# A change to a kernel

A Trainium2 kernel in Tile. Each change is traced through the code before it is run; then its result is given, and at the end why.

## The inputs

The reference program's inputs, by name, type and shape:

~~~text
x: float32 [2708, 128]
adj: float32 [2708, 2708]
L0_gnn_W: float32 [128, 128]
L1_gnn_msg_w: float32 [128, 256]
L1_gnn_msg_b: float32 [128]
L1_gnn_upd_w: float32 [128, 256]
L1_gnn_upd_b: float32 [128]
L1_gnn_ln_w: float32 [128]
L1_gnn_ln_b: float32 [128]
~~~

## The kernel

This version passes the check below.

~~~python
from contextlib import ExitStack
import numpy as np
import concourse.bass as bass
import concourse.tile as tile
from concourse import mybir
from concourse.masks import make_identity
from concourse._compat import with_exitstack
F32 = mybir.dt.float32
U32 = mybir.dt.uint32
BF16 = mybir.dt.bfloat16
I32 = mybir.dt.int32
AF = mybir.ActivationFunctionType
OP = mybir.AluOpType
AX = mybir.AxisListType
P = 128
BALL_EPS = 1e-5
MIN_NORM = 1e-15
DEN_EPS = 1e-10
LN_EPS = 1e-5
MAGIC = 1597463007.0
FAR = 6.103033
BREAKS = (11, 18)
CHUNKS = [(0, 16), (16, 22)]
GROUPS = [(0, 8), (8, 6), (14, 4), (18, 2), (20, 2)]
EARLY = 8
SPLIT = 16
RING = 7
def group_of(b):
    if b == 0:
        return [
            [(0, 1, 8), (1, 2, 8)],
            [(2, 4, 8), (4, 6, 4), (6, 8, 4)],
            [(8, 10, 4), (10, 12, 4), (12, 14, 4), (14, 16, 4)],
            [(16, 19, 4), (19, 22, 4)],
        ]
    s = [4, 2, 2, 1] if b == 1 else [2, 1, 1, 1] if b < 9 else [1] * 4
    return [[(0, 4, s[0]), (4, 8, s[1]), (8, 16, s[2]), (16, 22, s[3])]]
TILES = [6, 6, 5, 3, 8, 7, 5, 5, 4, 4, 4, 4, 4, 3, 3, 4, 3, 3, 3, 3, 3, 3, 3, 2, 1]
LATE = [0, 0, 0, 3, 2, 3, 2, 2, 1, 1, 2, 2, 2, 1, 1, 2, 1, 1, 2, 1, 2, 2, 2, 1, 1]
SPAN = 8192.0
def lists():
    out, t, c = [], 0, 0
    for b in range(22):
        for groups in group_of(b):
            n, late = TILES[len(out)], LATE[len(out)]
            wa = 8 * sum(g[2] for g in groups if g[0] < SPLIT)
            wb = 8 * sum(g[2] for g in groups if g[0] >= SPLIT)
            wa, wb = wa + 8 * (wa > 0), wb + 8 * (wb > 0)
            out.append((b, groups, c, wa, wb, t, n, late))
            t += n
            c += wa + wb
    return out, t, c
@with_exitstack
def hyperbolic_then_message_kernel(
    ctx: ExitStack,
    tc: tile.TileContext,
    adj: bass.AP,
    adj_t: bass.AP,
    x_nm: bass.AP,
    x_t: bass.AP,
    pack: bass.AP,
    table: bass.AP,
    out: bass.AP,
):
    nc = tc.nc
    N, D = adj.shape[0], P
    assert N % 2 == 0
    NB = (N + P - 1) // P
    NP = NB * P
    rows = [min(P, N - b * P) for b in range(NB)]
    full = NB if rows[-1] == P else NB - 1
    LISTS, NT, NC = lists()
    CMAX = max(v[3] + v[4] for v in LISTS)
    NL = len(LISTS)
    TMAX = max(TILES)
    const = ctx.enter_context(tc.tile_pool(name="const", bufs=1))
    big = ctx.enter_context(tc.tile_pool(name="big", bufs=1))
    sc = ctx.enter_context(tc.tile_pool(name="sc", bufs=1))
    ps = ctx.enter_context(tc.tile_pool(name="ps", bufs=2, space=bass.MemoryType.PSUM))
    pk = const.tile([P, pack.shape[1]], F32, name="pk")
    nc.scalar.dma_start(pk, pack)
    w0_sb, wT, rowvec, o = pk[:, :D], pk[:, D : 5 * D].rearrange("p (i d) -> p i d", d=D), {}, 5 * D
    for name in ("ub", "lw", "lb", "mbr"):
        rowvec[name] = pk[:, o : o + D]
        o += D
    mb, dg = pk[:, o : o + 1], pk[:, o + 1 : o + 1 + NB]
    xT = big.tile([P, NP], F32, name="xT")
    x_sb = big.tile([P, NB, D], F32, name="x_sb")
    for q, (to, of) in enumerate(((xT, x_t), (x_sb.rearrange("p b d -> p (b d)"), x_nm))):
        for h in range(2):
            s = slice(h * NP // 2, (h + 1) * NP // 2)
            nc.sync.dma_start(to[:, s], of[:, s])
    ident = const.tile([P, P], F32, name="ident")
    make_identity(nc, ident)
    ones = const.tile([P, P], F32, name="ones")
    nc.gpsimd.memset(ones, 1.0)
    nhalf = const.tile([P, 1], F32, name="nhalf")
    nc.gpsimd.memset(nhalf, -0.5)
    ones_b = const.tile([P, P], BF16, name="ones_b")
    nc.gpsimd.memset(ones_b, 1.0)
    tri = const.tile([P, P], BF16, name="tri")
    nc.gpsimd.affine_select(
        tri, ones_b, pattern=[[1, P]], compare_op=OP.is_gt, fill=0.0, base=0, channel_multiplier=-1
    )
    loose = dict(allow_small_or_imprecise_dtypes=True)
    iota = const.tile([P, TMAX * P], F32, name="iota")
    nc.gpsimd.iota(iota, pattern=[[1, TMAX * P]], base=0, channel_multiplier=0, **loose)
    iotaN = const.tile([P, P], F32, name="iotaN")
    nc.gpsimd.tensor_scalar(iotaN, iota[:, :P], float(N), 1.0, op0=OP.mult, op1=OP.add)
    nc.gpsimd.tensor_scalar_add(iota, iota, 0.5)
    place = const.tile([P, TMAX], F32, name="place")
    nc.gpsimd.iota(place, pattern=[[P, TMAX]], base=1, channel_multiplier=1, **loose)
    nc.gpsimd.tensor_scalar(place, place, SPAN, float(SPLIT * P), op0=OP.mult, op1=OP.add)
    zs = []
    for i in range(2):
        z = const.tile([P, CMAX + 1], F32, name=f"z{i}")
        nc.gpsimd.iota(z[:, 0:1], pattern=[[0, 1]], base=0, channel_multiplier=1, **loose)
        nc.gpsimd.tensor_scalar(z[:, 0:1], z[:, 0:1], float(N), 1.0, op0=OP.mult, op1=OP.add)
        zs.append(z)
    key = const.tile([P, SPLIT], I32, name="key")
    nc.gpsimd.iota(key, pattern=[[-1, SPLIT]], base=127 + 23, channel_multiplier=0)
    nc.vector.tensor_scalar(key, key, 23, None, op0=OP.logical_shift_left)
    kd = const.tile([P, SPLIT, P], BF16, name="kd")
    nc.gpsimd.affine_select(
        kd,
        key.bitcast(F32).unsqueeze(2).to_broadcast([P, SPLIT, P]),
        pattern=[[0, SPLIT], [-1, P]],
        compare_op=OP.is_equal,
        fill=0.0,
        base=0,
        channel_multiplier=1,
    )
    mrow = const.tile([1, 4, P], BF16, name="mrow")
    nc.gpsimd.iota(mrow, pattern=[[0, 4], [-1, P]], base=P, channel_multiplier=0, **loose)
    R = big.tile([P, NT, P], F32, name="R")
    J = const.tile([P, NT], U32, name="J")
    V = const.tile([P, NT], F32, name="V")
    rid = const.tile([P, NT], F32, name="rid")
    top = const.tile([P, NC], F32, name="top")
    limit = const.tile([P, NT], F32, name="limit")
    nc.gpsimd.memset(limit, N - 1.0)
    for _, _, _, wa, wb, t0, n, late in LISTS:
        if n > late:
            nc.gpsimd.memset(limit[:, t0 : t0 + n - late], SPLIT * P - 1.0)
    deg = const.tile([P, NL, 3], F32, name="deg")
    nc.gpsimd.memset(deg, 0.0)
    oe = const.tile([P, NL, 2], F32, name="oe")
    signs = const.tile([P, NB], F32, name="signs")
    poss = const.tile([P, NL], F32, name="poss")
    cap = const.tile([P, NL], F32, name="cap")
    least = const.tile([P, NL], F32, name="least")
    for l, (_, _, _, wa, wb, _, n, late) in enumerate(LISTS):
        nc.gpsimd.memset(cap[:, l : l + 1], float(n * P))
        nc.gpsimd.memset(least[:, l : l + 1], float((n - late) * P if wa and wb else 0))
    of_block = {b: [l for l, v in enumerate(LISTS) if v[0] == b] for b in range(NB)}
    def gather(o, src, at):
        nc.gpsimd.indirect_dma_start(
            out=o, out_offset=None, in_=src, in_offset=bass.IndirectOffsetOnAxis(ap=at, axis=0)
        )
    mx = big.tile([P, NB, D], F32, name="mx")
    y = big.tile([P, NB, D + 2], F32, name="y")
    nom = big.tile([P, NB, D + 2], F32, name="nom")
    def bank(name, bufs=2):
        return ps.tile([P, 512], F32, name=name, bufs=bufs)
    def flat(t):
        return t.rearrange("p b d -> p (b d)")
    def wide(t, n):
        return t.unsqueeze(1).to_broadcast([P, n, D])
    count = [0]
    def cols(n):
        count[0] += 1
        return sc.tile([P, n], F32, name=f"c{count[0]}")
    def rsqrt(v, n, pool=None):
        if pool is None:
            h, t, o = cols(n).bitcast(I32), cols(n), cols(n)
        else:
            h = pool.tile([P, n], I32, name="rh")
            t = pool.tile([P, n], F32, name="rt")
            o = pool.tile([P, n], F32, name="ro")
        nc.vector.tensor_scalar(h, v.bitcast(I32), 1, None, op0=OP.arith_shift_right)
        nc.vector.tensor_scalar(o.bitcast(I32), h, -1.0, MAGIC, op0=OP.mult, op1=OP.add)
        for _ in range(3):
            nc.vector.tensor_mul(t, o, o)
            nc.vector.scalar_tensor_tensor(t, t, -0.5, v, op0=OP.mult, op1=OP.mult)
            nc.vector.scalar_tensor_tensor(o, t, 1.5, o, op0=OP.add, op1=OP.mult)
        return o
    def root(ss, n):
        a, o = cols(n), cols(n)
        nc.vector.tensor_scalar_max(a, ss, MIN_NORM * MIN_NORM)
        q = rsqrt(a, n)
        nc.vector.tensor_mul(o, a, q)
        return o, q
    def artanh(v, n):
        z, zz, p, a, b = (cols(n) for _ in range(5))
        nc.vector.tensor_scalar_min(z, v, 1.0 - BALL_EPS)
        nc.vector.tensor_scalar(a, z, -1.0, 1.0, op0=OP.mult, op1=OP.add)
        nc.vector.reciprocal(a, a)
        nc.vector.scalar_tensor_tensor(b, z, 1.0, a, op0=OP.add, op1=OP.mult)
        nc.scalar.activation(b, b, AF.Ln)
        nc.vector.tensor_mul(zz, z, z)
        nc.vector.tensor_scalar_mul(p, zz, 1.0 / 15)
        for k in (13, 11, 9, 7, 5, 3):
            nc.vector.scalar_tensor_tensor(p, p, 1.0 / k, zz, op0=OP.add, op1=OP.mult)
        nc.vector.scalar_tensor_tensor(p, p, 1.0, z, op0=OP.add, op1=OP.mult)
        nc.vector.scalar_tensor_tensor(p, z, 0.25, p, op0=OP.is_lt, op1=OP.mult)
        nc.vector.scalar_tensor_tensor(a, z, 0.25, b, op0=OP.is_ge, op1=OP.mult)
        nc.vector.scalar_tensor_tensor(p, a, 0.5, p, op0=OP.mult, op1=OP.add)
        return p
    def touch(func, after):
        nc.scalar.activation(cols(1), after[:, 0:1], func)
    stream = ctx.enter_context(tc.tile_pool(name="stream", bufs=2))
    small = ctx.enter_context(tc.tile_pool(name="small", bufs=2))
    edge = ctx.enter_context(tc.tile_pool(name="edge", bufs=2))
    fin = ctx.enter_context(tc.tile_pool(name="fin", bufs=2))
    ss_x, ss_m = cols(NB), cols(NB)
    touch(AF.Ln, ones)
    quads = [(g, min(4, NB - g)) for g in range(0, NB, 4)]
    for g, n in quads:
        mp = bank("kx")
        for k in range(n):
            s = slice((g + k) * P, (g + k + 1) * P)
            nc.tensor.matmul(mp[:, k * P : (k + 1) * P], lhsT=xT[:, s], rhs=w0_sb, start=True, stop=True)
        setup = nc.scalar.copy(flat(mx[:, g : g + n, :]), mp[:, : n * P])
        t = small.tile([P, 4, D], F32, name="work", bufs=3)
        nc.vector.tensor_mul(t[:, :n, :], mx[:, g : g + n, :], mx[:, g : g + n, :])
        nc.vector.tensor_reduce(ss_m[:, g : g + n], t[:, :n, :], axis=AX.X, op=OP.add)
    for b in range(NB):
        t = small.tile([P, D], F32, name="junk")
        setup = nc.scalar.activation(t, x_sb[:, b, :], AF.Square, accum_out=ss_x[:, b : b + 1])
    xn, xq = root(ss_x, NB)
    ax = artanh(xn, NB)
    nc.vector.tensor_mul(ax, ax, xq)
    touch(AF.Tanh, ax)
    mxn, mxq = root(ss_m, NB)
    a, th, u, v, c = (cols(NB) for _ in range(5))
    nc.vector.tensor_mul(a, ax, mxn)
    nc.scalar.activation(u, a, AF.Exp, scale=-2.0)
    nc.scalar.activation(th, a, AF.Tanh)
    nc.vector.tensor_scalar_add(v, u, 1.0)
    nc.vector.reciprocal(v, v)
    nc.vector.tensor_mul(v, v, v)
    nc.vector.scalar_tensor_tensor(v, u, 4.0, v, op0=OP.mult, op1=OP.mult)
    nc.vector.tensor_scalar_max(v, v, BALL_EPS)
    nc.vector.reciprocal(v, v)
    nc.vector.tensor_mul(c, th, mxq)
    nc.vector.scalar_tensor_tensor(c, v, 2.0, c, op0=OP.mult, op1=OP.mult)
    nc.vector.memset(y[:, :, D + 1 : D + 2], 1.0)
    nc.vector.tensor_scalar(y[:, :, D], v, 2.0, -1.0, op0=OP.mult, op1=OP.add)
    for g, n in quads:
        nc.vector.tensor_mul(
            y[:, g : g + n, :D], mx[:, g : g + n, :], c[:, g : g + n].unsqueeze(2).to_broadcast([P, n, D])
        )
    ss, ssp = cols(NB), cols(NB)
    def layer0(b):
        aT = stream.tile([P, NB, P], F32, name="aT")
        nc.sync.dma_start(aT, adj_t[b])
        sgn = stream.tile([P, NB, P], BF16, name="sgn", bufs=1)
        nc.scalar.activation(sgn, aT, AF.Sign, accum_out=signs[:, b : b + 1])
        op = bank("mp")
        for j in range(NB):
            if j in BREAKS:
                yield
            nc.tensor.matmul(
                op[:, : D + 2], lhsT=aT[:, j, :], rhs=y[:, j, :], start=(j == 0), stop=(j == NB - 1)
            )
        nc.vector.scalar_tensor_tensor(
            nom[:, b, :], y[:, b, :], dg[:, b : b + 1], op[:, : D + 2], op0=OP.mult, op1=OP.add
        )
        v, t = nom[:, b, :D], small.tile([P, D], F32, name="junk")
        nc.scalar.activation(t, v, AF.Square, accum_out=ss[:, b : b + 1])
        t = small.tile([P, D], F32, name="junk_p", bufs=1)
        nc.vector.scalar_tensor_tensor(
            t, v, 0.0, v, op0=OP.max, op1=OP.mult, accum_out=ssp[:, b : b + 1]
        )
        yield sgn
    def keys(l, sgn):
        b, groups, c0, wa, wb, *_ = LISTS[l]
        w = len(groups) * P
        kp = bank("kx")
        nc.tensor.matmul(
            kp[:, :w], lhsT=ones_b[0:1, :], rhs=mrow.rearrange("p g m -> p (g m)")[:, :w], start=True, stop=False
        )
        for i, (j0, j1, _) in enumerate(groups):
            for j in range(j0, j1):
                q = j if j0 < SPLIT else j - SPLIT + 10
                nc.tensor.matmul(
                    kp[:, i * P : (i + 1) * P], lhsT=sgn[:, j, :], rhs=kd[:, q, :], start=False,
                    stop=(i == len(groups) - 1 and j == j1 - 1),
                )
        c = c0 + 8 * (wa > 0)
        for i, (_, _, S) in enumerate(groups):
            seg = kp[:, i * P : (i + 1) * P].rearrange("p (m s) -> p s m", s=S)
            for s in range(S):
                nc.vector.max(top[:, c : c + 8], seg[:, s, :])
                c += 8
        t = small.tile([P, 4 * P], BF16, name="junk_s", bufs=1)
        nc.scalar.activation(t[:, :w], kp[:, :w], AF.Sign, accum_out=poss[:, l : l + 1])
    EXP = 0x7F800000
    def extract(l):
        b, groups, c0, wa, wb, t0, n, late = LISTS[l]
        C = wa + wb
        def tmp(name, dt=F32, w=CMAX):
            return small.tile([P, w], dt, name=name)[:, :C]
        tk = top[:, c0 : c0 + C]
        u0, u1 = 8 * (wa > 0), C - 8 * (wb > 0)
        lead, rest = tmp("lead"), tmp("rest")
        nc.vector.tensor_scalar(
            lead.bitcast(I32)[:, u0:u1], tk.bitcast(I32)[:, u0:u1], EXP, None, op0=OP.bitwise_and
        )
        nc.vector.tensor_tensor(rest[:, u0:u1], tk[:, u0:u1], lead[:, u0:u1], op=OP.subtract)
        if wa:
            nc.vector.max(tk[:, 0:8], rest[:, 8:wa])
        if wb:
            nc.vector.max(tk[:, C - 8 : C], rest[:, wa : C - 8])
        m = tmp("m")
        parts = [(k, s) for k, s in ((0, slice(0, wa)), (1, slice(wa, C))) if s.stop > s.start]
        for k, s in parts:
            nc.vector.tensor_scalar(
                m[:, s], tk[:, s], 256.0, None, op0=OP.is_ge, op1=OP.add, accum_out=deg[:, l, k + 1 : k + 2]
            )
        whole = tmp("whole", I32)
        nc.scalar.copy(whole, tk)
        op = bank("sel", 1)
        db = small.tile([P, 3], BF16, name="db")
        nc.scalar.copy(db, deg[:, l, :])
        nc.tensor.matmul(op[:, 0:2], lhsT=tri, rhs=db[:, 1:3], start=True, stop=False)
        nc.tensor.matmul(op[:, 0:2], lhsT=ones_b, rhs=db[:, 0:2], start=False, stop=True)
        nc.scalar.copy(oe[:, l, :], op[:, 0:2])
        mid = small.tile([P, 2], F32, name="mid")
        nc.vector.scalar_tensor_tensor(mid, op[:, 0:2], -2.0, deg[:, l, 1:3], op0=OP.mult, op1=OP.subtract)
        for k, _ in parts:
            first = n - late if k and wa else 0
            dl = deg[:, l, k + 1 : k + 2]
            for k0 in range(first, n, 4):
                k1 = min(n, k0 + 4)
                r0 = small.tile([P, 4 * P], F32, name="work", bufs=3)[:, : (k1 - k0) * P]
                nc.scalar.activation(r0, iota[:, k0 * P : k1 * P], AF.Abs, scale=2.0, bias=mid[:, k : k + 1])
                o = flat(R[:, t0 + k0 : t0 + k1, :])
                if k and wa:
                    nc.vector.scalar_tensor_tensor(o, r0, dl, o, op0=OP.is_lt, op1=OP.add)
                else:
                    nc.vector.tensor_scalar(o, r0, dl, None, op0=OP.is_lt)
        yield
        scan, code = tmp("scan"), tmp("code")
        bits, low = tmp("bits", I32), tmp("low", I32)
        nc.vector.tensor_scalar(
            bits, tk.bitcast(I32), 16, 0x7F80, op0=OP.logical_shift_right, op1=OP.bitwise_and
        )
        nc.vector.tensor_scalar(low, whole, 255, None, op0=OP.bitwise_and)
        for k, s in parts:
            nc.vector.tensor_tensor_scan(scan[:, s], m[:, s], m[:, s], oe[:, l, k : k + 1], op0=OP.add, op1=OP.max)
            nc.vector.scalar_tensor_tensor(
                code[:, s], bits[:, s], 17281.0 + 768 * k, low[:, s], op0=OP.subtract, op1=OP.add
            )
        z = zs[l % 2][:, : C + 1]
        nc.vector.scalar_tensor_tensor(z[:, 1:], scan, SPAN, code, op0=OP.mult, op1=OP.add)
        F = small.tile([P, TMAX], U32, name="F", bufs=3)
        step = 512 // (C + 1)
        for k0 in range(0, n, step):
            k1 = min(n, k0 + step)
            w = k1 - k0
            t = slice(t0 + k0, t0 + k1)
            sp = bank("sel", 1)[:, : w * (C + 1)].rearrange("p (t c) -> p t c", t=w)
            for k in range(w):
                nc.tensor.matmul(sp[:, k, :], lhsT=R[:, t0 + k0 + k, :], rhs=z, start=True, stop=True)
            dist = small.tile([P, 512], F32, name="work", bufs=3)[:, : w * C].rearrange("p (t c) -> p t c", t=w)
            nc.vector.tensor_tensor(
                dist, sp[:, :, 1:], place[:, k0:k1].unsqueeze(2).to_broadcast([P, w, C]), op=OP.subtract
            )
            nc.scalar.copy(rid[:, t], sp[:, :, 0])
            near = small.tile([P, TMAX], F32, name="near")[:, :w]
            nc.vector.tensor_reduce(near, dist, axis=AX.X, op=OP.min, apply_absolute_value=True)
            nc.vector.scalar_tensor_tensor(J[:, t], near, -1.0, limit[:, t], op0=OP.add, op1=OP.min)
            nc.vector.scalar_tensor_tensor(
                F[:, k0:k1], J[:, t], float(b * P * N - 1), rid[:, t], op0=OP.add, op1=OP.add
            )
        for t in range(t0, t0 + n):
            gather(V[:, t : t + 1], adj.rearrange("i (j o) -> (i j) o", o=1), F[:, t - t0 : t - t0 + 1])
    x1, x1T = x_sb, xT
    s_nm = mx
    def layer0_end(b0, b1):
        n = b1 - b0
        sb = slice(b0, b1)
        den, r = nom[:, sb, D], nom[:, sb, D + 1]
        di, t, v, e, f = (cols(n) for _ in range(5))
        nc.vector.tensor_scalar_max(di, den, DEN_EPS)
        nc.vector.tensor_scalar_min(t, den, -DEN_EPS)
        nc.vector.scalar_tensor_tensor(di, den, 0.0, di, op0=OP.is_ge, op1=OP.mult)
        nc.vector.scalar_tensor_tensor(t, den, 0.0, t, op0=OP.is_lt, op1=OP.mult)
        nc.vector.tensor_add(di, di, t)
        nc.vector.reciprocal(di, di)
        nc.vector.tensor_mul(v, di, di)
        nc.vector.tensor_mul(v, v, ss[:, sb])
        tn, tq = root(v, n)
        a = artanh(tn, n)
        touch(AF.Gelu, a)
        nc.vector.scalar_tensor_tensor(e, a, 0.5, r, op0=OP.mult, op1=OP.mult)
        nc.vector.tensor_scalar(e, e, FAR, -FAR, op0=OP.min, op1=OP.max)
        nc.vector.tensor_mul(e, e, tq)
        nc.vector.tensor_mul(e, e, di)
        w, p = cols(n), cols(n)
        nc.vector.tensor_sub(w, ss[:, sb], ssp[:, sb])
        nc.vector.scalar_tensor_tensor(p, e, 0.0, ssp[:, sb], op0=OP.is_ge, op1=OP.mult)
        nc.vector.tensor_scalar(t, e, 0.0, None, op0=OP.is_lt)
        nc.vector.scalar_tensor_tensor(w, w, 0.0, t, op0=OP.max, op1=OP.mult)
        nc.vector.tensor_add(w, w, p)
        nc.vector.tensor_mul(t, e, e)
        nc.vector.tensor_mul(w, w, t)
        un, uq = root(w, n)
        nc.scalar.activation(f, un, AF.Tanh)
        nc.vector.tensor_mul(f, f, uq)
        nc.vector.tensor_mul(f, f, e)
        if b1 < NB:
            touch(AF.Ln, un)
        yield
        st, mv = sc.tile([P, n, 6], F32, name=f"st{b0}"), sc.tile([P, n, 2], F32, name=f"mv{b0}")
        parts = [(g, min(4, b1 - g)) for g in range(b0, b1, 4)]
        for g, gn in parts:
            tm = nom[:, g : g + gn, :D]
            for k in range(gn):
                nc.scalar.activation(nom[:, g + k, :D], nom[:, g + k, :D], AF.Relu, scale=f[:, g + k - b0 : g + k - b0 + 1])
            nc.vector.tensor_add(tm, tm, x_sb[:, g : g + gn, :])
            for k in range(gn):
                nc.vector.bn_stats(st[:, g + k - b0, :], nom[:, g + k, :D])
                nc.vector.bn_aggr(mv[:, g + k - b0, :], st[:, g + k - b0, :])
        ve = cols(n)
        nc.vector.tensor_scalar_add(ve, mv[:, :, 1], LN_EPS)
        rs = rsqrt(ve, n)
        yield
        for g, gn in parts:
            tp = bank("kx")
            for k in range(gn):
                i = g + k - b0
                nc.vector.tensor_scalar(
                    x1[:, g + k, :], nom[:, g + k, :D], mv[:, i, 0:1], rs[:, i : i + 1], op0=OP.subtract, op1=OP.mult
                )
                nc.tensor.transpose(tp[:, k * P : (k + 1) * P], x1[:, g + k, :], ident)
            nc.scalar.copy(x1T[:, g * P : (g + gn) * P], tp[:, : gn * P])
            dt = edge.tile([P, 4, D], F32, name="dt", bufs=1)
            for k0 in range(0, gn, 2):
                n2 = min(2, gn - k0)
                sd = bank("X")
                for k in range(n2):
                    i = slice((g + k0 + k) * P, (g + k0 + k + 1) * P)
                    nc.tensor.matmul(
                        sd[:, 2 * k * D : 2 * (k + 1) * D], lhsT=x1T[:, i], rhs=flat(wT[:, 0:2, :]), start=True, stop=True
                    )
                sd = sd.rearrange("p (b h d) -> p h b d", h=2, d=D)[:, :, :n2, :]
                last["ACT"] = nc.scalar.copy(dt[:, k0 : k0 + n2, :], sd[:, 1])
                i = slice(g + k0, g + k0 + n2)
                nc.vector.tensor_add(s_nm[:, i, :], sd[:, 0], wide(rowvec["mbr"], n2))
            nc.sync.dma_start(
                table[g * P : (g + gn) * P, :].rearrange("(b p) d -> p b d", p=P), dt[:, :gn, :]
            )
            last["DVE"] = nc.vector.tensor_add(nom[:, g : g + gn, :D], s_nm[:, g : g + gn, :], dt[:, :gn, :])
    last = {}
    ends, found, placed = [], [], []
    with tc.issue_after(setup.ins):
        for b in range(NB):
            work = layer0(b)
            next(work)
            for x in placed:
                next(x, None)
            placed = []
            next(work)
            for x in found:
                next(x)
            placed, found = found, []
            sgn = next(work)
            for l in of_block[b]:
                keys(l, sgn)
                found.append(extract(l))
            if b == 0 or b == NB - 1:
                for x in found:
                    next(x)
                    next(x, None)
                for x in placed:
                    next(x, None)
                found, placed = [], []
            for e in ends:
                next(e, None)
            for b0, b1 in CHUNKS:
                if b == b1 - 1 and b1 < NB:
                    ends.append(layer0_end(b0, b1))
                    next(ends[-1])
    for e in ends:
        for _ in e:
            pass
    with tc.high_priority():
        for _ in layer0_end(*CHUNKS[-1]):
            pass
    gd = nom
    for ins in last.values():
        ctx.enter_context(tc.issue_after(ins.ins))
    for g, n in quads:
        nc.scalar.activation(gd[:, g : g + n, :D], gd[:, g : g + n, :D], AF.Gelu)
        for k in range(n):
            nc.scalar.mul(gd[:, g + k, :D], gd[:, g + k, :D], dg[:, g + k : g + k + 1])
    xlb = y
    for g, n in quads:
        nc.vector.tensor_add(xlb[:, g : g + n, :D], x1[:, g : g + n, :], wide(rowvec["lb"], n))
    def moments(v, n, pool):
        st = pool.tile([P, n, 6], F32, name="st1")
        mv = pool.tile([P, n, 2], F32, name="mv1")
        for k in range(n):
            nc.vector.bn_stats(st[:, k, :], v[:, k, :])
            nc.vector.bn_aggr(mv[:, k, :], st[:, k, :])
        ve = pool.tile([P, n], F32, name="ve1")
        nc.vector.tensor_scalar_add(ve, mv[:, :, 1], LN_EPS)
        return mv, ve
    def inverse_root(ve, n, pool, last):
        if not last:
            return rsqrt(ve, n, pool)
        o = pool.tile([P, n], F32, name="ro")
        nc.gpsimd.tensor_tensor(o, ve, nhalf[:, 0:1].to_broadcast([P, n]), op=OP.pow)
        return o
    def update(h, k, b, ags):
        up = bank("sel", 1)
        s = slice(b * P, (b + 1) * P)
        nc.tensor.matmul(up[:, :D], lhsT=x1T[:, s], rhs=wT[:, 2, :], start=True, stop=False)
        for ag in ags:
            nc.tensor.matmul(up[:, :D], lhsT=ag, rhs=wT[:, 3, :], start=False, stop=False)
        nc.tensor.matmul(up[:, :D], lhsT=ones[0:1, :], rhs=rowvec["ub"][0:1, :], start=False, stop=True)
        nc.scalar.activation(h[:, k, :], up[:, :D], AF.Gelu)
    def finish(h, b0, n, pool, last):
        nc.vector.tensor_add(h, h, x1[:, b0 : b0 + n, :])
        mv, ve = moments(h, n, pool)
        rs = inverse_root(ve, n, pool, last)
        nb = pool.tile([P, n], F32, name="nb")
        nc.vector.scalar_tensor_tensor(nb, mv[:, :, 0], -1.0, rs, op0=OP.mult, op1=OP.mult)
        for k0 in range(0, n, 4):
            k1 = min(n, k0 + 4)
            v = h[:, k0:k1, :]
            for k in range(k0, k1):
                nc.scalar.activation(h[:, k, :], h[:, k, :], AF.Identity, scale=rs[:, k : k + 1], bias=nb[:, k : k + 1])
            nc.vector.tensor_mul(v, v, wide(rowvec["lw"], k1 - k0))
            nc.vector.tensor_add(v, v, xlb[:, b0 + k0 : b0 + k1, :D])
        mv, ve = moments(h, n, pool)
        rs = inverse_root(ve, n, pool, last)
        nb = pool.tile([P, n], F32, name="nb")
        nc.vector.scalar_tensor_tensor(nb, mv[:, :, 0], -1.0, rs, op0=OP.mult, op1=OP.mult)
        for k in range(n):
            nc.scalar.activation(h[:, k, :], h[:, k, :], AF.Identity, scale=rs[:, k : k + 1], bias=nb[:, k : k + 1])
            r = rows[b0 + k]
            nc.sync.dma_start(out[(b0 + k) * P : (b0 + k) * P + r, :], h[:r, k, :])
    def ring(w):
        return edge.tile([P, 4, P], F32, name="dd", bufs=RING)[:, :w, :]
    def messages(b, ag, tiles, first, final, bins, room=ring):
        for q, k0 in enumerate(range(0, len(tiles), 4)):
            ts = tiles[k0 : k0 + 4]
            w = len(ts)
            dd = room(w)
            X = bank(bins[q % len(bins)]).rearrange("p (t d) -> p t d", d=D)[:, :w, :]
            rv = edge.tile([P, 4, P], F32, name="rv", bufs=3)
            for k, t in enumerate(ts):
                gather(dd[:, k, :], table[: SPLIT * P] if t in soon else table, J[:, t : t + 1])
                nc.tensor.matmul(X[:, k, :], lhsT=R[:, t, :], rhs=s_nm[:, b, :], start=True, stop=True)
                nc.vector.tensor_scalar(
                    rv[:, k, :], iotaN, rid[:, t : t + 1], V[:, t : t + 1], op0=OP.is_equal, op1=OP.mult
                )
            nc.vector.tensor_tensor(dd, X, dd, op=OP.add)
            nc.scalar.activation(dd, dd, AF.Gelu)
            for k in range(w):
                nc.tensor.matmul(
                    ag[:, :P],
                    lhsT=dd[:, k, :],
                    rhs=rv[:, k, :],
                    start=(first and k0 == 0 and k == 0),
                    stop=(final and k0 + k == len(tiles) - 1),
                )
    def own(b, ag):
        nc.tensor.matmul(ag[:, :P], lhsT=gd[:, b, :D], rhs=ident, start=True, stop=False)
    early, late, soon = {}, {}, set()
    for b in range(NB):
        spans = [(t0, t0 + n - lt, t0 + n) for l in of_block[b] for *_, t0, n, lt in [LISTS[l]]]
        early[b] = [t for a, e, _ in spans for t in range(a, e)]
        late[b] = [t for _, e, z in spans for t in range(e, z)]
        soon.update(early[b])
    slab, quads_in = stream.tile([P, NB, P], F32, name="aT"), [0, 0]
    def roomy(w):
        quads_in[0] += 1
        if quads_in[0] <= RING:
            return ring(w)
        quads_in[1] += w
        return slab[:, quads_in[1] - w : quads_in[1], :]
    for b in range(EARLY):
        ag = bank("ag", 1)
        own(b, ag)
        messages(b, ag, early[b], False, True, ["X"], roomy)
        nc.scalar.copy(gd[:, b, :D], ag[:, :P])
    for g0, gn in GROUPS:
        h = gd[:, g0 : g0 + gn, :D]
        for b in range(g0, g0 + gn):
            ag = bank("mp")
            agT = edge.tile([P, P], F32, name="agT")
            if b < EARLY:
                messages(b, ag, late[b], True, True, ["X", "kx"])
            else:
                own(b, ag)
                messages(b, ag, early[b] + late[b], False, True, ["X", "kx"])
            nc.scalar.copy(agT, ag[:, :P])
            update(h, b - g0, b, [agT, gd[:, b, :D]] if b < EARLY else [agT])
        finish(h, g0, gn, fin, last=(g0 + gn == NB))
    bad = sc.tile([P, NL], F32, name="bad")
    nc.vector.tensor_add(bad, oe[:, :, 1], deg[:, :, 2])
    nc.vector.tensor_tensor(bad, bad, cap, op=OP.is_gt)
    low_ = sc.tile([P, NL], F32, name="low_")
    nc.vector.tensor_tensor(low_, oe[:, :, 1], least, op=OP.is_lt)
    nc.vector.tensor_add(bad, bad, low_)
    runs = []
    for _, _, c0, wa, wb, *_ in LISTS:
        if runs and runs[-1][2:4] == (wa, wb):
            runs[-1] = (*runs[-1][:4], runs[-1][4] + 1)
        else:
            runs.append((c0, 0, wa, wb, 1))
    seconds = [
        top[:, c0 : c0 + k * (wa + wb)].rearrange("p (k w) -> p k w", w=wa + wb)[:, :, s]
        for c0, _, wa, wb, k in runs
        for s in ([slice(0, 8)] if wa else []) + ([slice(wa + wb - 8, wa + wb)] if wb else [])
    ]
    bad1 = sc.tile([P, len(seconds) + 2], F32, name="bad1")
    for i, v in enumerate(seconds):
        k = v.shape[1]
        f = small.tile([P, NL, 8], F32, name="bits3")[:, :k, :]
        nc.vector.tensor_scalar(f.bitcast(I32), v.bitcast(I32), EXP, None, op0=OP.bitwise_and)
        nc.vector.tensor_tensor(f, v, f, op=OP.subtract)
        nc.vector.tensor_reduce(bad1[:, i : i + 1], f, axis=AX.XY, op=OP.max)
    nc.vector.tensor_reduce(
        bad1[:, -2:-1], top.rearrange("p (k e) -> p k e", e=8)[:, :, 7], axis=AX.X, op=OP.max
    )
    nc.vector.tensor_scalar(bad1[:, :-1], bad1[:, :-1], 256.0, None, op0=OP.is_ge)
    nc.vector.tensor_reduce(bad1[:, -1:], bad, axis=AX.X, op=OP.max)
    flags = sc.tile([P, 2], F32, name="flags")
    nc.vector.tensor_reduce(flags[:, 0:1], bad1, axis=AX.X, op=OP.max)
    nc.vector.tensor_reduce(flags[:, 1:2], poss, axis=AX.X, op=OP.add)
    nc.vector.tensor_scalar(
        flags[:, 1:2], flags[:, 1:2], float(P * sum(len(v[1]) for v in LISTS)), None, op0=OP.not_equal
    )
    cnt = sc.tile([P, 2], F32, name="cnt")
    nc.vector.tensor_reduce(cnt[:, 0:1], signs, axis=AX.X, op=OP.add)
    nc.vector.tensor_reduce(cnt[:, 1:2], deg.rearrange("p l k -> p (l k)"), axis=AX.X, op=OP.add)
    bp = bank("sel", 1)
    nc.tensor.matmul(bp[:, 0:2], lhsT=ones, rhs=flags, start=True, stop=True)
    nc.tensor.matmul(bp[:, 2:4], lhsT=ones, rhs=cnt, start=True, stop=True)
    tot = sc.tile([P, 4], F32, name="tot")
    nc.scalar.copy(tot, bp[:, 0:4])
    nc.vector.tensor_tensor(tot[:, 2:3], tot[:, 2:3], tot[:, 3:4], op=OP.not_equal)
    nc.vector.tensor_add(tot[:, 0:1], tot[:, 0:1], tot[:, 1:2])
    nc.vector.tensor_add(tot[:, 0:1], tot[:, 0:1], tot[:, 2:3])
    flag = sc.tile([P, 1], I32, name="flag")
    nc.vector.tensor_copy(flag, tot[:, 0:1])
    dense = nc.values_load(flag[0:1, 0:1], min_val=0, max_val=2 * P + 1)
    with tc.If(dense > 0):
        with tc.tile_pool(name="dn", bufs=1) as dn:
            room = R.rearrange("p t i -> p (t i)")
            dT, sT, agT, row = (room[:, k * NP : (k + 1) * NP] for k in range(4))
            ge = flat(mx)
            nc.vector.memset(agT, 0.0)
            for c0 in range(0, NP, 512):
                c1_ = min(NP, c0 + 512)
                dp = bank("mp")
                nc.tensor.matmul(dp[:, : c1_ - c0], lhsT=wT[:, 1, :], rhs=x1T[:, c0:c1_], start=True, stop=True)
                nc.vector.tensor_copy(dT[:, c0:c1_], dp[:, : c1_ - c0])
                sp = bank("kx")
                nc.tensor.matmul(sp[:, : c1_ - c0], lhsT=wT[:, 0, :], rhs=x1T[:, c0:c1_], start=True, stop=True)
                nc.vector.tensor_scalar_add(sT[:, c0:c1_], sp[:, : c1_ - c0], mb)
            with tc.For_i(0, N, 1) as i:
                nc.sync.dma_start(row[:, :N], adj[bass.ds(i, 1), :].to_broadcast([P, N]))
                nc.scalar.activation(ge[:, :N], dT[:, :N], AF.Gelu, bias=sT[:, bass.ds(i, 1)])
                nc.vector.tensor_mul(ge[:, :N], ge[:, :N], row[:, :N])
                nc.vector.tensor_reduce(agT[:, bass.ds(i, 1)], ge[:, :N], axis=AX.X, op=OP.add)
            for b in range(NB):
                h = dn.tile([P, 1, D], F32, name="h")
                update(h, 0, b, [agT[:, b * P : (b + 1) * P]])
                finish(h, b, 1, dn, last=False)
_INS = [
    "x",
    "adj",
    "L0_gnn_W",
    "L1_gnn_msg_w",
    "L1_gnn_msg_b",
    "L1_gnn_upd_w",
    "L1_gnn_upd_b",
    "L1_gnn_ln_w",
    "L1_gnn_ln_b",
]
def by_partition(a, w):
    n = a.shape[0]
    nb = (n + P - 1) // P
    whole = np.zeros((nb * P, w), a.dtype)
    whole[:n] = a.reshape(n, w)
    return whole.reshape(nb, P, w).transpose(1, 0, 2).reshape(P, nb * w)
def layouts(x, adj, w0, msg_w, msg_b, upd_w, upd_b, ln_w, ln_b):
    n = adj.shape[0]
    nb = (n + P - 1) // P
    whole = np.zeros((nb * P, nb * P), adj.dtype)
    whole[:n, :n] = adj
    np.fill_diagonal(whole, 0.0)
    t = whole.reshape(nb, P, nb, P).transpose(0, 3, 2, 1)
    xt = np.zeros((P, nb * P), x.dtype)
    xt[:, :n] = x.T
    parts = [w0] + [w[:, h * P : (h + 1) * P].T for w in (msg_w, upd_w) for h in (0, 1)]
    parts += [np.broadcast_to(v, (P, P)) for v in (upd_b, ln_w, ln_b, msg_b)]
    parts += [msg_b.reshape(P, 1), by_partition(np.diagonal(adj), 1)]
    return {
        "adj_t": np.ascontiguousarray(t),
        "x_nm": by_partition(x, P),
        "x_t": xt,
        "pack": np.ascontiguousarray(np.concatenate(parts, axis=1)),
    }
def kernel(**inputs):
    import numpy as _np
    import concourse.bacc as _bacc
    import concourse.tile as _tile
    from concourse import mybir as _mybir
    from concourse.bass_utils import run_bass_kernel_spmd as _run
    nc = _bacc.Bacc("TRN2", target_bir_lowering=False, num_devices=1)
    arrays = {}
    def put(name, a):
        a = _np.ascontiguousarray(a)
        arrays[f"in_{name}_dram"] = a
        return nc.dram_tensor(f"in_{name}_dram", a.shape, _mybir.dt.from_np(a.dtype), kind="ExternalInput").ap()
    arrays_in = [_np.asarray(inputs[name]) for name in _INS]
    adj = put("adj", arrays_in[1])
    args = {name: put(name, a) for name, a in layouts(*arrays_in).items()}
    shape = arrays_in[0].shape
    table = nc.dram_tensor("table_dram", (-(-shape[0] // P) * P, P), F32, kind="Internal").ap()
    out = nc.dram_tensor("out_0_dram", shape, _mybir.dt.from_np(_np.dtype("float32")), kind="ExternalOutput").ap()
    with _tile.TileContext(nc) as tc:
        hyperbolic_then_message_kernel(
            tc,
            adj,
            *args.values(),
            table,
            out,
        )
    r = _run(nc, [arrays], core_ids=[0])
    return r.results[0]["out_0_dram"]
~~~

## The check

Each version is built for the chip and then run in the instruction-level simulator with its race detector on. The run must end, and the outputs must be finite and agree with the reference within bounds. A version can fail by a data race, a semaphore race, a deadlock, NaN or inf, wrong values, a read of memory that it has not written, or a refusal by the build. The simulator fills memory that was never written with NaN and refuses most reads of bytes that still belong to an earlier tile. Tile gives a tile its slot at its first write; tiles of one tag take their slots in the order in which the code first writes them, while other ready work may be reordered; a deadlock over slots is found when the kernel is built.

## Change 1, to the kernel above

~~~diff
--- before.py
+++ after.py
@@ -59,6 +59,7 @@
     x_nm: bass.AP,
     x_t: bass.AP,
     pack: bass.AP,
+    diag: bass.AP,
     table: bass.AP,
     out: bass.AP,
 ):
@@ -134,7 +135,6 @@
     nc.gpsimd.iota(mrow, pattern=[[0, 4], [-1, P]], base=P, channel_multiplier=0, **loose)
     R = big.tile([P, NT, P], F32, name="R")
     J = const.tile([P, NT], U32, name="J")
-    V = const.tile([P, NT], F32, name="V")
     rid = const.tile([P, NT], F32, name="rid")
     top = const.tile([P, NC], F32, name="top")
     limit = const.tile([P, NT], F32, name="limit")
@@ -146,6 +146,7 @@
     nc.gpsimd.memset(deg, 0.0)
     oe = const.tile([P, NL, 2], F32, name="oe")
     signs = const.tile([P, NB], F32, name="signs")
+    same = const.tile([P, NB], F32, name="same")
     poss = const.tile([P, NL], F32, name="poss")
     cap = const.tile([P, NL], F32, name="cap")
     least = const.tile([P, NL], F32, name="least")
@@ -169,7 +170,7 @@
     count = [0]
     def cols(n):
         count[0] += 1
-        return sc.tile([P, n], F32, name=f"c{count[0]}")
+        return sc.tile([P, NB], F32, name=f"c{count[0]}")[:, :n]
     def rsqrt(v, n, pool=None):
         if pool is None:
             h, t, o = cols(n).bitcast(I32), cols(n), cols(n)
@@ -250,12 +251,19 @@
         nc.vector.tensor_mul(
             y[:, g : g + n, :D], mx[:, g : g + n, :], c[:, g : g + n].unsqueeze(2).to_broadcast([P, n, D])
         )
-    ss, ssp = cols(NB), cols(NB)
+    ss, ssp = (sc.tile([P, NB], F32, name=name) for name in ("ss", "ssp"))
     def layer0(b):
         aT = stream.tile([P, NB, P], F32, name="aT")
         nc.sync.dma_start(aT, adj_t[b])
         sgn = stream.tile([P, NB, P], BF16, name="sgn", bufs=1)
         nc.scalar.activation(sgn, aT, AF.Sign, accum_out=signs[:, b : b + 1])
+        vb = stream.tile([P, P], F32, name="vb")
+        nc.sync.dma_start(vb, diag[:, b * P : (b + 1) * P].to_broadcast([P, P]))
+        eq = stream.tile([P, NB, P], mybir.dt.uint8, name="eq", bufs=1)
+        nc.vector.scalar_tensor_tensor(
+            eq, aT, 1.0, vb.unsqueeze(1).to_broadcast([P, NB, P]),
+            op0=OP.mult, op1=OP.is_equal, accum_out=same[:, b : b + 1],
+        )
         op = bank("mp")
         for j in range(NB):
             if j in BREAKS:
@@ -300,7 +308,7 @@
         b, groups, c0, wa, wb, t0, n, late = LISTS[l]
         C = wa + wb
         def tmp(name, dt=F32, w=CMAX):
-            return small.tile([P, w], dt, name=name)[:, :C]
+            return small.tile([P, w], dt, name=name, bufs=2 if name == "whole" else 1)[:, :C]
         tk = top[:, c0 : c0 + C]
         u0, u1 = 8 * (wa > 0), C - 8 * (wb > 0)
         lead, rest = tmp("lead"), tmp("rest")
@@ -354,7 +362,6 @@
             )
         z = zs[l % 2][:, : C + 1]
         nc.vector.scalar_tensor_tensor(z[:, 1:], scan, SPAN, code, op0=OP.mult, op1=OP.add)
-        F = small.tile([P, TMAX], U32, name="F", bufs=3)
         step = 512 // (C + 1)
         for k0 in range(0, n, step):
             k1 = min(n, k0 + step)
@@ -371,16 +378,12 @@
             near = small.tile([P, TMAX], F32, name="near")[:, :w]
             nc.vector.tensor_reduce(near, dist, axis=AX.X, op=OP.min, apply_absolute_value=True)
             nc.vector.scalar_tensor_tensor(J[:, t], near, -1.0, limit[:, t], op0=OP.add, op1=OP.min)
-            nc.vector.scalar_tensor_tensor(
-                F[:, k0:k1], J[:, t], float(b * P * N - 1), rid[:, t], op0=OP.add, op1=OP.add
-            )
-        for t in range(t0, t0 + n):
-            gather(V[:, t : t + 1], adj.rearrange("i (j o) -> (i j) o", o=1), F[:, t - t0 : t - t0 + 1])
     x1, x1T = x_sb, xT
     s_nm = mx
     def layer0_end(b0, b1):
         n = b1 - b0
         sb = slice(b0, b1)
+        count[0] = 0
         den, r = nom[:, sb, D], nom[:, sb, D + 1]
         di, t, v, e, f = (cols(n) for _ in range(5))
         nc.vector.tensor_scalar_max(di, den, DEN_EPS)
@@ -494,8 +497,6 @@
         ctx.enter_context(tc.issue_after(ins.ins))
     for g, n in quads:
         nc.scalar.activation(gd[:, g : g + n, :D], gd[:, g : g + n, :D], AF.Gelu)
-        for k in range(n):
-            nc.scalar.mul(gd[:, g + k, :D], gd[:, g + k, :D], dg[:, g + k : g + k + 1])
     xlb = y
     for g, n in quads:
         nc.vector.tensor_add(xlb[:, g : g + n, :D], x1[:, g : g + n, :], wide(rowvec["lb"], n))
@@ -555,9 +556,16 @@
             for k, t in enumerate(ts):
                 gather(dd[:, k, :], table[: SPLIT * P] if t in soon else table, J[:, t : t + 1])
                 nc.tensor.matmul(X[:, k, :], lhsT=R[:, t, :], rhs=s_nm[:, b, :], start=True, stop=True)
-                nc.vector.tensor_scalar(
-                    rv[:, k, :], iotaN, rid[:, t : t + 1], V[:, t : t + 1], op0=OP.is_equal, op1=OP.mult
+            k = 0
+            while k < w:
+                n = next((i for i in range(1, w - k) if ts[k + i] != ts[k] + i), w - k)
+                nc.vector.tensor_tensor(
+                    rv[:, k : k + n, :],
+                    iotaN.unsqueeze(1).to_broadcast([P, n, P]),
+                    rid[:, ts[k] : ts[k] + n].unsqueeze(2).to_broadcast([P, n, P]),
+                    op=OP.is_equal,
                 )
+                k += n
             nc.vector.tensor_tensor(dd, X, dd, op=OP.add)
             nc.scalar.activation(dd, dd, AF.Gelu)
             for k in range(w):
@@ -568,6 +576,10 @@
                     start=(first and k0 == 0 and k == 0),
                     stop=(final and k0 + k == len(tiles) - 1),
                 )
+    def scaled(o, b, ag):
+        v = edge.tile([P, P], F32, name="v")
+        nc.sync.dma_start(v, diag[:, b * P : (b + 1) * P].to_broadcast([P, P]))
+        nc.vector.tensor_mul(o, ag[:, :P], v)
     def own(b, ag):
         nc.tensor.matmul(ag[:, :P], lhsT=gd[:, b, :D], rhs=ident, start=True, stop=False)
     early, late, soon = {}, {}, set()
@@ -587,7 +599,7 @@
         ag = bank("ag", 1)
         own(b, ag)
         messages(b, ag, early[b], False, True, ["X"], roomy)
-        nc.scalar.copy(gd[:, b, :D], ag[:, :P])
+        scaled(gd[:, b, :D], b, ag)
     for g0, gn in GROUPS:
         h = gd[:, g0 : g0 + gn, :D]
         for b in range(g0, g0 + gn):
@@ -598,7 +610,7 @@
             else:
                 own(b, ag)
                 messages(b, ag, early[b] + late[b], False, True, ["X", "kx"])
-            nc.scalar.copy(agT, ag[:, :P])
+            scaled(agT, b, ag)
             update(h, b - g0, b, [agT, gd[:, b, :D]] if b < EARLY else [agT])
         finish(h, g0, gn, fin, last=(g0 + gn == NB))
     bad = sc.tile([P, NL], F32, name="bad")
@@ -636,20 +648,26 @@
     nc.vector.tensor_scalar(
         flags[:, 1:2], flags[:, 1:2], float(P * sum(len(v[1]) for v in LISTS)), None, op0=OP.not_equal
     )
-    cnt = sc.tile([P, 2], F32, name="cnt")
+    cnt = sc.tile([P, 3], F32, name="cnt")
     nc.vector.tensor_reduce(cnt[:, 0:1], signs, axis=AX.X, op=OP.add)
     nc.vector.tensor_reduce(cnt[:, 1:2], deg.rearrange("p l k -> p (l k)"), axis=AX.X, op=OP.add)
+    nc.vector.tensor_reduce(cnt[:, 2:3], same, axis=AX.X, op=OP.add)
+    low = sc.tile([P, 1], F32, name="lowest")
+    nc.vector.tensor_reduce(low, dg, axis=AX.X, op=OP.min)
+    nc.vector.scalar_tensor_tensor(flags[:, 1:2], low, 0.0, flags[:, 1:2], op0=OP.is_le, op1=OP.add)
     bp = bank("sel", 1)
     nc.tensor.matmul(bp[:, 0:2], lhsT=ones, rhs=flags, start=True, stop=True)
-    nc.tensor.matmul(bp[:, 2:4], lhsT=ones, rhs=cnt, start=True, stop=True)
-    tot = sc.tile([P, 4], F32, name="tot")
-    nc.scalar.copy(tot, bp[:, 0:4])
-    nc.vector.tensor_tensor(tot[:, 2:3], tot[:, 2:3], tot[:, 3:4], op=OP.not_equal)
-    nc.vector.tensor_add(tot[:, 0:1], tot[:, 0:1], tot[:, 1:2])
-    nc.vector.tensor_add(tot[:, 0:1], tot[:, 0:1], tot[:, 2:3])
+    nc.tensor.matmul(bp[:, 2:5], lhsT=ones, rhs=cnt, start=True, stop=True)
+    tot = sc.tile([P, 5], F32, name="tot")
+    nc.scalar.copy(tot, bp[:, 0:5])
+    nc.vector.tensor_tensor(
+        tot[:, 2:4], tot[:, 2:4], tot[:, 4:5].to_broadcast([P, 2]), op=OP.not_equal
+    )
+    for k in (1, 2, 3):
+        nc.vector.tensor_add(tot[:, 0:1], tot[:, 0:1], tot[:, k : k + 1])
     flag = sc.tile([P, 1], I32, name="flag")
     nc.vector.tensor_copy(flag, tot[:, 0:1])
-    dense = nc.values_load(flag[0:1, 0:1], min_val=0, max_val=2 * P + 1)
+    dense = nc.values_load(flag[0:1, 0:1], min_val=0, max_val=3 * P + 2)
     with tc.If(dense > 0):
         with tc.tile_pool(name="dn", bufs=1) as dn:
             room = R.rearrange("p t i -> p (t i)")
@@ -684,10 +702,10 @@
     "L1_gnn_ln_w",
     "L1_gnn_ln_b",
 ]
-def by_partition(a, w):
+def by_partition(a, w, pad=0.0):
     n = a.shape[0]
     nb = (n + P - 1) // P
-    whole = np.zeros((nb * P, w), a.dtype)
+    whole = np.full((nb * P, w), pad, a.dtype)
     whole[:n] = a.reshape(n, w)
     return whole.reshape(nb, P, w).transpose(1, 0, 2).reshape(P, nb * w)
 def layouts(x, adj, w0, msg_w, msg_b, upd_w, upd_b, ln_w, ln_b):
@@ -701,12 +719,15 @@
     xt[:, :n] = x.T
     parts = [w0] + [w[:, h * P : (h + 1) * P].T for w in (msg_w, upd_w) for h in (0, 1)]
     parts += [np.broadcast_to(v, (P, P)) for v in (upd_b, ln_w, ln_b, msg_b)]
-    parts += [msg_b.reshape(P, 1), by_partition(np.diagonal(adj), 1)]
+    parts += [msg_b.reshape(P, 1), by_partition(np.diagonal(adj), 1, 1.0)]
+    diag = np.ones((1, nb * P), adj.dtype)
+    diag[0, :n] = np.diagonal(adj)
     return {
         "adj_t": np.ascontiguousarray(t),
         "x_nm": by_partition(x, P),
         "x_t": xt,
         "pack": np.ascontiguousarray(np.concatenate(parts, axis=1)),
+        "diag": diag,
     }
 def kernel(**inputs):
     import numpy as _np
~~~

### Trace

1. The hunks in order:
- `diag` is a new DRAM argument.
- `V` is dropped, and `same` [P, NB] is added to `const`.
- `cols` now makes [P, NB] tiles and slices them. `ss` and `ssp` get their own tags.
- `layer0` gains `vb` (2 bufs), `eq` (uint8, 1 buf), a DMA and a VectorE compare with an accumulator output.
- `tmp` in `extract` gets `bufs=2 if name == "whole" else 1`, where the pool default was 2. `F` and the `V` gathers go.
- `layer0_end` resets `count[0] = 0`, so tags `c1...` recur.
- The `dg` scaling of `gd` goes. `rv` is built in runs from `rid`.
- `scaled` is added with tag `v` in `edge`, replacing two ScalarE copies.
- The tail widens `cnt` and `tot` and adds `lowest`.
- The host adds `diag` and pads with 1.0.

2. Arguments. `layouts` returns adj_t, x_nm, x_t, pack, diag, and the call passes `*args.values(), table, out`. The signature has `pack, diag, table, out`, so the binding holds.
`diag` is [1, 22·128], and a slice [1, 128] `.to_broadcast([P, P])` is a DMA source with a repeat. The Trainium skill's DMA page allows a source to repeat.

3. `cols` and the reset. Which tiles share a tag now? The prelude's c1, c2, ... are last used by the `y` products, before any `layer0_end`. `ss` and `ssp`, which live longer, were moved off.
Chunk (0,16) starts at b = 15, resumes at b = 16 and b = 17, and is drained. Only then does chunk (16,22) start and reset to 0.
Between the yields no other caller uses `cols`, since `finish` passes a pool to `rsqrt`. Each reuse therefore follows, in code order, the last reader of the old tile. This closes.

4. The compare in `layer0`. `eq` is written from `aT` and `vb`, both in SBUF and starting at partition 0, so both are in the same start quadrant. `accum_out=same[:, b : b + 1]` is fp32.
Off the diagonal `aT[p, j, m]` is adj[128b+m, 128j+p], and `vb` holds diag[128b+m] along m, so the count is of off-diagonal entries equal to their row's diagonal. All 22 columns of `same` are written before the tail reads them. `eq` is never read, which costs only its slot. This closes.

5. Space, as increments. Added: `vb` 2·512, `eq` 22·128 = 2816, `v` 2·512, `same` about 96, a total near 4960 bytes.
Freed: the largest list is 16·8 + 8 = 136 columns, or 544 bytes, and seven tags lose one copy, which is 3808. `V` is 99·4 = 396, `F` about 96, and the shared `cols` tags about 2 KiB. The sum falls, so space closes.

6. The `tmp` change. Which of its tiles live across the `yield`? `lead` and `rest` end before it. `scan`, `code`, `bits` and `low` begin after it.
Two cross it. The first is `whole`, written by `nc.scalar.copy(whole, tk)` and read by `low`; it keeps two slots.
The second is `m`, written by `nc.vector.tensor_scalar(m[:, s], tk[:, s], 256.0, ...)` and read after the yield by `tensor_tensor_scan(scan[:, s], m[:, s], m[:, s], ...)`. It now has one slot. The question is whether two `m` tiles are ever alive at once.

7. Order of the two halves, with list numbers (block 0 has lists 0 to 3, block b has list b+3).
- b = 0: `for x in found: next(x); next(x, None)` runs first(0), second(0), first(1), and so on. One `m` at a time.
- b = 1: nothing to resume, and `found` becomes [4].
- b = 2: first(4); `placed` = [4], `found` = [5].
- b = 3: `for x in placed` gives second(4), then first(5).
- b = 12, middle: second(13), then first(14).

In the steady state each second half precedes the next first half, so one slot suffices.

8. The last trip, b = 21. At entry `placed` = [22] and `found` = [23]. second(22) runs, then first(23) writes `m`(23), and `placed` = [23]. After `keys(24)`, `found` = [24].
The test `b == NB - 1` holds. The code then runs `for x in found: next(x); next(x, None)`, giving first(24) and second(24), and only after that `for x in placed: next(x, None)`, giving second(23).
So `m`(24) is first written while `m`(23) still has its reader, the scan of list 23, ahead of it in code order. With two slots this fitted; with one it does not.

9. Can reordering rescue it by running the scan of list 23 first? That scan writes tile `scan`(23), whose tag also has one slot. Tiles of one tag are first written in code order, and `scan`(24) is written in second(24), before `scan`(23).
`scan`(24) reads `m`(24). `m`(24) needs the slot of `m`(23). `m`(23) is released only after the instruction that writes `scan`(23). That instruction must follow the first write of `scan`(24).
The cycle is `m`(24) → `scan`(23) → `scan`(24) → `m`(24). List 23 has a nonempty part, since its wa and wb come from groups on both sides of SPLIT, so its scan exists. Nothing in the cycle depends on data or timing.

10. `whole` in the same trip: `whole`(23) and `whole`(24) hold two slots, so it does not block. `z` uses `zs[1]` for list 23 and `zs[0]` for 24, so these do not collide. The finding rests on `m` alone.

11. The runs in `messages`. For ts = [4, 5, 6, 9] with w = 4 and k = 0, the first mismatch is i = 3, so n = 3; then k = 3 and n = 1. All w columns of `rv` are written. `rid` is broadcast along the free dimension and no partition step arises. The index is in bounds.

12. `scaled` reads `ag` in PSUM and `v` in SBUF, which is one PSUM tensor input and so within the PSUM page's limit. It writes fp32 SBUF. Self terms no longer carry `dg`, but `own` adds into the same `ag` that is multiplied by the row's diagonal. For b < 8 the early and late parts are scaled separately and summed in `update`. Values close.

13. Tail. `bp[:, 2:5]` takes three columns, and `tot[:, 2:4]` is compared with `tot[:, 4:5]`, so signs and degrees are both tested against `same`. The bound 3·P + 2 covers 2·128 flags plus two comparisons. `dg` is padded with 1.0, so the minimum is not pulled to 0 by padding rows. This closes.

14. Weighing. The added operands, indices and arithmetic hold, and no refusal over space or operands was found. The single-slot `m` in the last block forms a slot cycle on every schedule, and it is met at build time before any value can be wrong. The forecast is a deadlock over slots, found while the kernel is built.

Verdict before the run: it deadlocks (chance of passing: 5 in 100).

### Result

The version deadlocked.

~~~text
DeadlockException: Deadlock detected!
Tile m_3316 (needed by I-3317, InstTensorScalarPtr from kernel.py::326) is waiting for a slot of tag 'm' (without tag= or offset=, a tile's tag is its name) of pool 'small' (bufs=1); all of that tag's slots are held by m_3252.
Tile code_3355 (needed by I-3361, InstTensorScalarPtr from kernel.py::360) is waiting for a slot of tag 'code' (without tag= or offset=, a tile's tag is its name) of pool 'small' (bufs=1); all of that tag's slots are held by code_3336.
Tile v_4004 (needed by I-4005, InstDMACopy from kernel.py::581) is waiting for a slot of tag 'v' (without tag= or offset=, a tile's tag is its name) of pool 'edge' (bufs=2); all of that tag's slots are held by v_3950, v_3977.
Tile agT_3928 (needed by I-3952, InstTensorTensor from kernel.py::582) is waiting for a slot of tag 'agT' (without tag= or offset=, a tile's tag is its name) of pool 'edge' (bufs=2); all of that tag's slots are held by agT_3869, agT_3901.
Tile mp_3986 (needed by I-4002, InstMatmult from kernel.py::572) is waiting for a slot of tag 'mp' (without tag= or offset=, a tile's tag is its name) of pool 'ps' (bufs=2); all of that tag's slots are held by mp_3927, mp_3959.
Tile rv_4061 (needed by I-4070, InstTensorTensor from kernel.py::562) is waiting for a slot of tag 'rv' (without tag= or offset=, a tile's tag is its name) of pool 'edge' (bufs=3); all of that tag's slots are held by rv_3990, rv_4017, rv_4039.
Tile dd_4294 (needed by I-4299, InstDMACopy from kernel.py::158) is waiting for a slot of tag 'dd' (without tag= or offset=, a tile's tag is its name) of pool 'edge' (bufs=7); all of that tag's slots are held by dd_3988, dd_4015, dd_4037, dd_4059, dd_4188, dd_4225, dd_4262.
Tile X_4364 (needed by I-4369, InstMatmult from kernel.py::558) is waiting for a slot of tag 'X' (without tag= or offset=, a tile's tag is its name) of pool 'ps' (bufs=2); all of that tag's slots are held by X_4295, X_4327.
[cut]
~~~

## Trying a fix

Steps 8 and 9 found it: m_3316 is list 24's, m_3252 list 23's; code_3355 (list 23) likewise waits behind code_3336 (list 24). The cut message's later waits likely follow. Draining placed first restores step 7's order for every single-slot tag and costs no space.

~~~diff
--- before.py
+++ after.py
@@ -475,8 +475,8 @@
                 found.append(extract(l))
             if b == 0 or b == NB - 1:
+                for x in placed:
+                    next(x, None)
                 for x in found:
                     next(x)
-                    next(x, None)
-                for x in placed:
                     next(x, None)
                 found, placed = [], []
~~~

At b = 21 the order becomes second(23), first(24), second(24), so the scan of list 23 releases its m before list 24 writes one, and scan, code, bits and low follow the same order. At b = 0 placed is empty. No tile or byte is added. The remaining risk is a fault that the build never reached, such as in the recurring cols tags, the new compare or the scaling; their recount finds none. Chance of passing: 87 in 100.

The patched version passed the check.

The pass confirms that draining `placed` before `found` removes the slot cycle, and that the single slots, the space and the new operands hold for the check; the patched version was not run on a chip. The patch cures the fault for the check and keeps the whole change. It gives up only that list 24's two halves come ahead of list 23's second half in code order at b = 21.

## Why change 1 failed

The rule is the check's statement on slots: a tile takes its slot at its first write, and tiles of one tag are first written in code order. A tag with one slot therefore needs the last use of the older tile to be reachable without the newer tile of that tag, whether the wait would come by data or by the order of first writes in another tag, as it does here through `scan`. Before the change the pool's `bufs=2` let two lists be open at once, so the reversed flush did no harm.

On a chip. The build stops while the instructions are being ordered, so no program exists and nothing reaches a chip.

The trace in hindsight. Steps 8 and 9 decided it: the reversed order in the last trip, then the proof that reordering cannot help. The slots and bytes recount correctly: seven tags at 544 bytes give 3808 freed, and 4960 bytes are added.

One count in step 13 is false: "covers 2·128 flags plus two comparisons". After the `is_le` addition `flags[:, 1:2]` can reach 2, so the bound is 128 + 256 + 2, which is 3·P + 2.

The printed part of the message shows `code` rather than `scan` as the next tag stuck. That follows from the cycle: `code`(24) needs no `m` to be written, but it is held until the write of `z` that also reads `scan`(24), and `scan`(24) waits for `m`(24). The patched version settles that, with the older list flushed first, one slot suffices for `m` as well as for `scan`, `code`, `bits` and `low`. No second fault showed.

To carry over. When a change cuts the slots of tags used by a generator with a yield, list the tiles that live across the yield and check the order of its halves in every trip, above all in a last trip that flushes newer work before older.
